# Phase B expert weight loads: separate completion semaphores for the two weight matrices, and paced issue of the ring refills

A Trainium2 kernel in raw Bass for eight cores, reviewed for correctness before it was run.

## The reference

~~~python
import numpy as np
import jax
import jax.numpy as jnp
def _softmax(x, axis=-1):
    return jax.nn.softmax(x, axis=axis)
def _gelu(x):
    return jax.nn.gelu(x, approximate=True)
def _silu(x):
    return jax.nn.silu(x)
def _sigmoid(x):
    return jax.nn.sigmoid(x)
def _layernorm(x, axis=-1, eps=1e-5):
    m = jnp.mean(x, axis=axis, keepdims=True)
    v = jnp.var(x, axis=axis, keepdims=True)
    return (x - m) / jnp.sqrt(v + eps)
def _scatter_add(tgt, idx, src, axis=0):
    return tgt.at[idx].add(src)
def _segment_sum(src, seg, n):
    return jax.ops.segment_sum(src, seg, n)
kernel_name = 'mk_seq_preln_d1_jaxref_1024_1d2050'
def setup_inputs(seed: int = 0):
    np.random.seed(seed)
    _w = jnp.asarray
    def _L0_attn_setup():
        import jax, jax.numpy as jnp
        import numpy as np
        import math
        from functools import partial
        N_HEAD = 16
        CHUNK = 64
        key = jax.random.key(seed)
        ks = jax.random.split(key, 5)
        B, T, D = (4, 4096, 1024)
        s = 0.02
        return {'x': jax.random.normal(ks[0], (B, T, D), jnp.float32), 'Wq': jax.random.normal(ks[1], (D, D), jnp.float32) * s, 'Wk': jax.random.normal(ks[2], (D, D), jnp.float32) * s, 'Wv': jax.random.normal(ks[3], (D, D), jnp.float32) * s, 'Wo': jax.random.normal(ks[4], (D, D), jnp.float32) * s, 'alpha_raw': jnp.zeros((1, N_HEAD, 1, 1), jnp.float32), 'beta_raw': jnp.zeros((1, N_HEAD, 1, 1), jnp.float32)}
    _L0_attn_in = _L0_attn_setup()
    def _L0_ffn_setup():
        import jax, jax.numpy as jnp
        import numpy as np
        DM, NE, ES, ESZ = (1024, 16, 4, 64)
        BATCH, SEQ = (8, 2048)
        key = jax.random.key(seed)
        k = jax.random.split(key, 5)
        scale = 0.02
        return {'x': jax.random.normal(k[0], (BATCH, SEQ, DM), dtype=jnp.float32), 'controller': jax.random.normal(k[1], (DM, NE, ES), dtype=jnp.float32) * scale, 'f1': jax.random.normal(k[2], (DM, NE, ES, ESZ), dtype=jnp.float32) * scale, 'f2': jax.random.normal(k[3], (NE, ES, ESZ, DM), dtype=jnp.float32) * scale, 'bias': jax.random.normal(k[4], (NE, ES, ESZ), dtype=jnp.float32) * scale}
    _L0_ffn_in = _L0_ffn_setup()
    _d = {
        "L0_attn_x": _L0_attn_in["x"],
        "L0_attn_Wq": _L0_attn_in["Wq"],
        "L0_attn_Wk": _L0_attn_in["Wk"],
        "L0_attn_Wv": _L0_attn_in["Wv"],
        "L0_attn_Wo": _L0_attn_in["Wo"],
        "L0_attn_alpha_raw": _L0_attn_in["alpha_raw"],
        "L0_attn_beta_raw": _L0_attn_in["beta_raw"],
        "L0_ffn_controller": _L0_ffn_in["controller"],
        "L0_ffn_f1": _L0_ffn_in["f1"],
        "L0_ffn_f2": _L0_ffn_in["f2"],
        "L0_ffn_bias": _L0_ffn_in["bias"],
    }
    _x0 = _d["L0_attn_x"]
    _d["L0_attn_x"] = jax.random.normal(jax.random.fold_in(jax.random.key(seed), 1), (16, 2048, 1024), dtype=_x0.dtype)
    del _x0
    return _d
def reference(L0_attn_x, L0_attn_Wq, L0_attn_Wk, L0_attn_Wv, L0_attn_Wo, L0_attn_alpha_raw, L0_attn_beta_raw, L0_ffn_controller, L0_ffn_f1, L0_ffn_f2, L0_ffn_bias):
    def _L0_attn_ref(x, Wq, Wk, Wv, Wo, alpha_raw, beta_raw):
        import jax, jax.numpy as jnp
        import numpy as np
        import math
        from functools import partial
        N_HEAD = 16
        CHUNK = 64
        B, T, D = x.shape
        H, C = (N_HEAD, CHUNK)
        DH = D // H
        N = T // C
        def proj(W):
            return (x @ W.T).reshape(B, T, H, DH).transpose(0, 2, 1, 3)
        q = proj(Wq)
        k = proj(Wk)
        v = proj(Wv)
        k = k / jnp.maximum(jnp.linalg.norm(k, axis=-1, keepdims=True), 1e-12)
        alpha = jax.nn.sigmoid(alpha_raw) * 0.5
        beta = jax.nn.sigmoid(beta_raw) * 2.0
        def chunks(a):
            return a.reshape(B, H, N, C, DH).transpose(2, 0, 1, 3, 4)
        qc_all, kc_all, vc_all = (chunks(q), chunks(k), chunks(v))
        mask = jnp.triu(jnp.ones((C, C), bool), 1)
        scale = 1.0 / math.sqrt(DH)
        def t_step(M, kv):
            k_t, v_t = kv
            Mk = jnp.einsum('bhde,bhe->bhd', M, k_t)
            forget = Mk[..., :, None] * k_t[..., None, :]
            write = v_t[..., :, None] * k_t[..., None, :]
            return (M - alpha * forget + beta * write, None)
        def chunk_step(M, qkv):
            qi, ki, vi = qkv
            scores = jnp.einsum('bhid,bhjd->bhij', qi, ki) * scale
            scores = jnp.where(mask, -jnp.inf, scores)
            attn = jax.nn.softmax(scores, axis=-1)
            attn_out = jnp.einsum('bhij,bhjd->bhid', attn, vi)
            mem_out = jnp.einsum('bhid,bhde->bhie', qi, M)
            chunk_out = attn_out + 0.1 * mem_out
            kv = (jnp.moveaxis(ki, 2, 0), jnp.moveaxis(vi, 2, 0))
            M, _ = jax.lax.scan(t_step, M, kv)
            return (M, chunk_out)
        M0 = jnp.zeros((B, H, DH, DH), x.dtype)
        _, outs = jax.lax.scan(chunk_step, M0, (qc_all, kc_all, vc_all))
        out = outs.transpose(1, 0, 3, 2, 4).reshape(B, T, D)
        return out @ Wo.T
    def _L0_ffn_ref(x, controller, f1, f2, bias):
        import jax, jax.numpy as jnp
        import numpy as np
        DM, NE, ES, ESZ = (1024, 16, 4, 64)
        BATCH, SEQ = (8, 2048)
        ne = controller.shape[1]
        d = x.shape[-1]
        grouped = x.reshape(x.shape[:-2] + (-1, ne, d))
        logits = jnp.einsum('...btd,des->...btes', grouped, controller)
        tie = jnp.linspace(0.0, 1e-06, ne, dtype=logits.dtype).reshape(ne, 1, 1)
        logits = logits + tie
        perm = (logits == jnp.max(logits, axis=-3, keepdims=True)).astype(x.dtype)
        sel = jnp.einsum('...btd,...btes->...besd', grouped, perm)
        inner = jax.nn.relu(jnp.einsum('...besd,desf->...besf', sel, f1) + bias)
        inter = jnp.einsum('...besf,esfd->...besd', inner, f2)
        out = jnp.einsum('...besd,...btes->...btd', inter, perm)
        return out.reshape(x.shape)
    x = L0_attn_x
    x = x + _L0_attn_ref(_layernorm(x, axis=-1), L0_attn_Wq, L0_attn_Wk, L0_attn_Wv, L0_attn_Wo, L0_attn_alpha_raw, L0_attn_beta_raw)
    x = x + _L0_ffn_ref(_layernorm(x, axis=-1), L0_ffn_controller, L0_ffn_f1, L0_ffn_f2, L0_ffn_bias)
    return x
~~~

## The kernel before

This version passed the check below.

Parts that the change does not touch are left out, as marked.

~~~python
import numpy as np
from contextlib import ExitStack
import concourse.bass as bass
import concourse.mybir as mybir
from concourse.bass_utils import run_bass_kernel_spmd
F32 = mybir.dt.float32
BF16 = mybir.dt.bfloat16
AF = mybir.ActivationFunctionType
ALU = mybir.AluOpType
AX = mybir.AxisListType.X
NCORE = 8
TC = 4096
D = 1024
NH = 16
NT = 32
NCONST = 16 * 14
PREP = 13
NY = 8
NR = 10
NPRE = 4
class Signal:
    def __init__(self, sem):
        self.sem = sem
        self.n = 0
    def on(self, ins, by=1):
        ins.then_inc(self.sem, by)
        self.n += by
        return self.n
def hrow(h):
    return (h % 2) * 8 + h // 2
def build_nc():
    nc = bass.Bass("TRN2", target_bir_lowering=False)
    ap = {}
    def din(name, shape):
        ap[name] = nc.dram_tensor(name, shape, F32, kind="ExternalInput").ap()
        return ap[name]
    x_h = din("x", [TC, D])
    wq_h = din("wqT", [D, D])
# ... lines 39 to 53 left out
    out_h = nc.dram_tensor("out", [TC, D], F32, kind="ExternalOutput").ap()
    x1_d = nc.dram_tensor("x1d", [TC, D], BF16, kind="Internal").ap()
    f1_d = nc.dram_tensor("f1d", [4096, D], BF16, kind="Internal").ap()
    f2_d = nc.dram_tensor("f2d", [4096, D], BF16, kind="Internal").ap()
    with ExitStack() as ctx:
        def sb(stack, name, shape, dt=BF16):
            return stack.enter_context(nc.sbuf_tensor(name, shape, dt))
        def ps(stack, name, shape, dt=F32):
            return stack.enter_context(nc.psum_tensor(name, shape, dt))
        def sem(name):
            return ctx.enter_context(nc.semaphore(name))
# ... lines 65 to 81 left out
        phase_b(nc, ctx, sb, ps, sem, locals())
    return nc
def choice_load(y, env, n):
    y.dma_start(out=env["y_sb"][n % NY], in_=env["x1_d"][n * 128:n * 128 + 128, :]).then_inc(env["s_yx"][n % NY], 16)
# ... lines 86 to 109 left out
def phase_a(nc, ctx, sb, ps, sem, env):
# ... lines 111 to 113 left out
    tie_sb, ctrl_sb, bias_sb, gmask_sb = env["tie_sb"], env["ctrl_sb"], env["bias_sb"], env["gmask_sb"]
    f1_d, f2_d, f1_h, f2_h = env["f1_d"], env["f2_d"], env["f1_h"], env["f2_h"]
    s_ident = sem("s_ident")
    s_const = sem("s_const")
# ... lines 118 to 134 left out
    s_kraw = sem("s_kraw")
    s_v = sem("s_v")
    s_q = sem("s_q")
    s_tq = sem("s_tq")
# ... lines 139 to 155 left out
    s_pw = sem("s_pw")
    s_w = sem("s_w")
    s_ph = sem("s_ph")
    s_h = sem("s_h")
# ... lines 160 to 175 left out
    with ExitStack() as pa:
# ... lines 177 to 204 left out
        A = [sb(pa, f"A{k}", [128, 1024]) for k in range(5)]
        AI = [sb(pa, f"AI{k}", [128, 1024]) for k in range(6)]
        B = [sb(pa, f"B{k}", [128, 1024]) for k in range(5)]
        W = [sb(pa, f"W{k}", [128, 1024]) for k in range(2)]
        Wf = sb(pa, "Wf", [128, 1024])
        RHS = sb(pa, "RHS", [128, 1024])
# ... lines 211 to 213 left out
        PT = [sb(pa, f"PT{b}", [128, 1024]) for b in range(2)]
# ... lines 215 to 228 left out
        def heads(ap):
            return ap.rearrange("p (h c) -> p h c", c=64)
        def by_mask(m):
            return m[:, :].unsqueeze(1).broadcast_to([128, 16, 64])
        def home(h, s, k):
            return s if h % 2 == 0 or k % 2 == 0 else 1 - s
        def xbuf(t):
            return x_sb[(t + 3) % 7]
        def sync(y):
            def load_x(t, part):
# ... lines 239 to 249 left out
            for i in range(0, NT + 3):
                if i + 3 < NT:
                    y.wait_ge(s_v, 2 * i + 1)
                    if i > 3:
                        y.wait_ge(s_x1, 2 * (i - 3))
                    load_x(i + 3, 0)
                    y.wait_ge(s_v, 2 * i + 2)
                    load_x(i + 3, 1)
                    y.wait_ge(s_q, 2 * i + 1)
# ... lines 259 to 272 left out
        def pool(g):
# ... lines 274 to 293 left out
            def cast(u, part):
                if not 0 <= u < NT:
                    return
                w_h, w_d = (f1_h, f1_d) if part < 4 else (f2_h, f2_d)
                r, c = u * 128 + part % 4 // 2 * 64, part % 2 * 512
                g.dma_start(out=w_d[r:r + 64, c:c + 512], in_=w_h[r:r + 64, c:c + 512]).then_inc(s_cast, 16)
# ... lines 300 to 343 left out
        def act(s):
# ... lines 345 to 358 left out
            def v_half(i, hf):
                s.wait_ge(s_pv, 2 * i + hf + 1)
                s.copy(v_tm[i % 3][:, hf * 512:hf * 512 + 512], (psD0, psD1)[hf][:, :]).then_inc(s_v, 1)
            def q_half(i, hf):
                s.wait_ge(s_pq, 2 * i + hf + 1)
# ... lines 364 to 427 left out
        def pe(t):
# ... lines 429 to 454 left out
            def x_turn(i):
                t.wait_ge(s_xn, i + 1)
                if i > 0:
                    t.wait_ge(s_v, 2 * i - 1)
                for kc in range(8):
                    ins = t.transpose(psT[:, kc * 128:(kc + 1) * 128], xn_tm[:, kc * 128:(kc + 1) * 128], ident_bf[:])
                ins.then_inc(s_tx, 1)
            def q_part(i, hf, lo, hi):
                if hf == 1:
                    t.wait_ge(s_v, 2 * i + 2)
                elif i + 1 < NT:
                    t.wait_ge(s_xfm, i + 2)
                else:
                    t.wait_ge(s_v, 2 * i + 1)
                for kc in range(lo, hi):
                    ins = t.matmul((psD0, psD1)[hf][:, :], xn_fm[i % 2][:, kc * 128:(kc + 1) * 128],
# ... lines 471 to 536 left out
            def factor(u, k):
                if 6 * u + k > 0:
                    t.wait_ge(s_w, 6 * u + k)
                t.wait_ge(s_ai, 6 * u + k + 1)
                for h in range(NH):
# ... lines 542 to 549 left out
            def state_h(e):
                t.wait_ge(s_w, 6 * e + 6)
                t.wait_ge(s_rhs, e + 1)
                t.wait_ge(s_o, e + 1)
# ... lines 554 to 592 left out
            def o_value(u, s, h):
                p, hr = (h % 2) * 64, hrow(h)
                c = s * 512 + (h // 2) * 64
                return t.matmul(psY[p:p + 64, c:c + 64], v_tm[u % 3][s * 64:s * 64 + 64, h * 64:h * 64 + 64],
                                Pn[s * 64:s * 64 + 64, hr * 64:hr * 64 + 64],
                                start=False, stop=True, tile_position=(s * 64, p), skip_group_check=True)
# ... lines 599 to 698 left out
        def dve(v):
# ... lines 700 to 703 left out
                    v.wait_ge(s_ln, 2 * t)
                v.bn_stats(bst[:, 0:6], xt[:, 0:512]).then_inc(s_stat, 1)
                v.bn_stats(bst[:, 6:12], xt[:, 512:1024]).then_inc(s_stat, 1)
                v.wait_ge(s_stat, 3 * t + 2)
                v.bn_aggr(mv[:, 0:2], bst[:, 0:12]).then_inc(s_stat, 1)
            def normal(t):
                v.wait_ge(s_ln, 2 * t + 2)
                if t > 0:
                    v.wait_ge(s_tx, t)
                v.tensor_scalar(xn_tm[:], xbuf(t)[:], mv[:, 0:1], rstd[:, 1:2],
                                ALU.subtract, ALU.mult).then_inc(s_xn, 1)
            def plus_eye(u, k):
                if k == 0:
                    v.wait_ge(s_mask, 2 * u + 1)
                else:
                    v.wait_ge(s_a, 4 * u + k)
                v.tensor_tensor(heads(AI[k][:, :]), heads(A[k][:, :]), by_mask(eye2), ALU.add).then_inc(s_ai, 1)
            def factor(u, k):
                v.wait_ge(s_pw, 6 * u + k + 1)
                v.tensor_copy((Wf if k == 5 else W[k % 2])[:], psW[:, 0:1024]).then_inc(s_w, 1)
            def x1_half(e, hf):
                if hf == 0:
                    if e > 1:
                        v.wait_ge(s_x1st[e % 2], 32 * (e // 2))
                v.wait_ge(s_pwo, 2 * e + hf + 1)
                v.tensor_add(x1_sb[e % 2][:, hf * 512:hf * 512 + 512], xbuf(e)[:, hf * 512:hf * 512 + 512],
                             (psD0, psD1)[hf][:, :]).then_inc(s_x1, 1)
            prep = Signal(s_prep)
            prep.on(v.memset(ones3[:], 1.0))
            prep.on(v.memset(cst[:, 0:1], 1e-5))
            stats(0)
            normal(0)
            prep.on(v.memset(onesblk[:], 0.0))
            prep.on(v.memset(H_sb[:], 0.0))
            prep.on(v.memset(M_sb[:], 0.0))
            zero = prep.on(v.memset(Ms_sb[:], 0.0))
            v.wait_ge(s_prep, zero)
            prep.on(v.memset(onesblk[0:64, 0:64], 1.0))
            prep.on(v.memset(onesblk[64:128, 64:128], 1.0))
            for i in range(-1, NT + 3):
                u, e = i - 2, i - 3
                proj = 0 <= i < NT
                solve = 0 <= u < NT
                ends = 0 <= e < NT
                if ends:
                    v.wait_ge(s_pa, 5 * e + 5)
                    v.tensor_tensor(heads(AI[5][:, :])[:, :, 0:32], heads(psX)[:, :, 0:32],
                                    eye2[:, 0:32].unsqueeze(1).broadcast_to([128, 16, 32]), ALU.add).then_inc(s_ai, 1)
                    factor(e, 3)
                    factor(e, 4)
                    factor(e, 5)
                if solve:
                    plus_eye(u, 0)
                    plus_eye(u, 1)
                if ends:
                    v.wait_ge(s_ph, e + 1)
                    v.tensor_add(H_sb[:], H_sb[:], psY).then_inc(s_h, 1)
                if proj:
                    v.wait_ge(s_sq, i + 1)
                    v.reduce_sum(kss[:, :].unsqueeze(2), heads(sq_sb[:, :]), axis=AX).then_inc(s_kss, 1)
                    v.wait_ge(s_kss, i + 1)
                    v.tensor_scalar_max(kss[:], kss[:], 1e-24).then_inc(s_kmax, 1)
                if solve:
                    plus_eye(u, 2)
                if ends:
                    v.wait_ge(s_pm, e + 1)
                    if e > 0:
                        v.wait_ge(s_ms, e)
                    v.tensor_add(M_sb[:], M_sb[:], psY).then_inc(s_m, 1)
                if i + 1 < NT:
                    v.wait_ge(s_tx, i + 2)
                    v.tensor_copy(xn_fm[(i + 1) % 2][:], psT).then_inc(s_xfm, 1)
                if solve:
                    v.wait_ge(s_pkh, u + 1)
                    v.tensor_add(RHS[:, :].rearrange("p (b a c) -> p b a c", b=2, a=8),
                                 v_tm[u % 3][:, :].rearrange("p (a b c) -> p b a c", a=8, b=2),
                                 psY.rearrange("p (b a c) -> p b a c", b=2, a=8)).then_inc(s_rhs, 1)
                if i + 2 < NT:
                    stats(i + 2)
                if solve:
                    plus_eye(u, 3)
                    factor(u, 0)
                if i + 2 < NT:
                    normal(i + 2)
                if proj:
                    v.wait_ge(s_tk, i + 1)
                    v.tensor_copy(k_fm[i % 3][:], psT).then_inc(s_kfm, 1)
                if solve:
                    factor(u, 1)
                if i == -1:
                    v.wait_ge(s_esig, 1)
                    plus = prep.on(v.tensor_scalar_add(ab_sb[:, :], ab_sb[:, :], 1.0))
                    v.wait_ge(s_prep, plus)
                    sig = prep.on(v.reciprocal(ab_sb[:, :], ab_sb[:, :]))
                    v.wait_ge(s_prep, sig)
                    prep.on(v.tensor_scalar_mul(nega[:], ab_sb[:, 0:8], -0.5))
                    prep.on(v.tensor_scalar_mul(b01[:], ab_sb[:, 8:16], 0.2))
                    v.wait_ge(s_const, NCONST)
                    prep.on(v.tensor_copy(heads(AI[5][:, :]), by_mask(eye2)))
                    assert prep.n == PREP
                if solve:
                    factor(u, 2)
                if proj:
                    v.wait_ge(s_tq, i + 1)
                    v.tensor_copy(q_fm[i % 3], psT1).then_inc(s_qfm, 1)
                if i == NT + 2:
                    choice_norm(v, env, 0)
                    choice_norm(v, env, 1)
                    choice_stats(v, env, 2)
                if ends:
                    x1_half(e, 0)
                if i == NT + 1:
                    choice_stats(v, env, 0)
                if i == NT + 2:
                    choice_stats(v, env, 3)
                if ends:
                    x1_half(e, 1)
                if solve:
                    plus_eye(u, 4)
                if i == NT + 1:
                    choice_stats(v, env, 1)
                if i == NT + 2:
                    choice_norm(v, env, 2)
                    choice_norm(v, env, 3)
        with nc.Block() as block:
            block.gpsimd(pool)
            block.sync(sync)
            block.scalar(act)
            block.tensor(pe)
            block.vector(dve)
def phase_b(nc, ctx, sb, ps, sem, env):
    x1_d, out_h = env["x1_d"], env["out_h"]
    f1_d, f2_d = env["f1_d"], env["f2_d"]
    ident_bf, ones3, y_sb = env["ident_bf"], env["ones3"], env["y_sb"]
    s_x, s_stat, s_ln, s_y = env["s_yx"], env["s_ystat"], env["s_yln"], env["s_y"]
    tie_sb, ctrl_sb, bias_sb, gmask_sb = env["tie_sb"], env["ctrl_sb"], env["bias_sb"], env["gmask_sb"]
    s_ty = sem("b_ty")
    s_yf = sem("b_yf")
    s_log = sem("b_log")
    s_max = sem("b_max")
    s_perm = sem("b_perm")
    s_tp = sem("b_tp")
    s_permT = sem("b_permT")
    s_psel = sem("b_psel")
    s_tps = sem("b_tps")
    s_pselT = sem("b_pselT")
    s_pg = sem("b_pg")
    s_ga = sem("b_ga")
    s_gv = sem("b_gv")
    s_w = [sem(f"b_w{r}") for r in range(NR)]
    s_pf1 = sem("b_pf1")
    s_relu = sem("b_relu")
    s_pf2 = sem("b_pf2")
    s_iv = sem("b_iv")
    s_ia = sem("b_ia")
    s_xs = [sem(f"b_xs{b}") for b in range(4)]
    s_pt = sem("b_pt")
    s_sv = sem("b_sv")
    s_sa = sem("b_sa")
    s_psc = sem("b_psc")
    s_outf = sem("b_outf")
    s_out = [sem(f"b_out{b}") for b in range(3)]
    with ExitStack() as pb:
        R = sb(pb, "R", [128, 65536])
        ring = sb(pb, "ring", [128, NR * 2048])
        pselT_sb = sb(pb, "pselT_sb", [128, 4096])
        yf_sb = [sb(pb, f"yf{b}", [128, 1024]) for b in range(2)]
        psel_sb = [sb(pb, f"psel{b}", [128, 256]) for b in range(3)]
        perm_sb = sb(pb, "perm_sb", [64, 128])
        permT_sb = sb(pb, "permT_sb", [128, 64])
        mx_sb = sb(pb, "mx_sb", [64, 8], F32)
        inner_sb = [sb(pb, f"inner{b}", [128, 128]) for b in range(2)]
        P = [ps(pb, f"P{b}", [128, 1024]) for b in range(4)]
        psYT = P[2][:, 0:512].bitcast(BF16)
        psL = P[2][0:64, 512:640]
        psPT = P[3][:, 512:1024].bitcast(BF16)[:, 0:64]
        psST = P[3][:, 0:512].bitcast(BF16)[:, 0:256]
        psF = [P[3][:, 0:128], P[3][:, 512:640]]
        rows_ps = [P[2][:, 0:512].bitcast(BF16), P[2][:, 512:1024].bitcast(BF16),
                   P[3][:, 0:512].bitcast(BF16), P[3][:, 512:1024].bitcast(BF16)]
        log3 = psL.rearrange("p (a b) -> p a b", b=16)
        xs_sb = [ring[:, 4096 + b * 1024:5120 + b * 1024] for b in range(4)]
        outf_sb = [ring[:, 8192 + b * 2048:10240 + b * 2048].bitcast(F32) for b in range(3)]
        rows_sb = [ring[:, 14336 + k * 1024:15360 + k * 1024] for k in range(4)]
        R_tile = R[:, :].rearrange("p (cb l h r) -> p cb l h r", cb=16, l=16, h=2)
        R_expert = R[:, :].rearrange("p (c b t e g) -> p c b t e g", c=8, b=2, t=32, e=32)
        def place(e):
            return R_expert[:, :, e // 32, :, e % 32, :]
        def half_tiles(ap):
            return ap.rearrange("p (c t g) -> p c t g", c=4, t=32)
        def gather_place(n, q):
            return R_tile[:, 4 * q:4 * q + 4, n % 16, :, :].rearrange("p cb h r -> p h cb r")
        def gathered_ps(q):
            return P[q % 2][:, 0:1024].rearrange("p (h cb r) -> p h cb r", h=2, cb=4)
        def w1(p):
            return ring[:, (p % NR) * 2048:(p % NR) * 2048 + 1024]
        def w2(p):
            return ring[:, (p % NR) * 2048 + 1024:(p % NR) * 2048 + 2048]
        def landed(m):
            p = m % 32
            return 32 * (m // 32 * ((31 - p % NR) // NR + 1) + p // NR + 1)
        def sync(y):
            def load_y(n):
                if n >= NY:
                    y.wait_ge(s_pg, 4 * (n - NY + 1))
                choice_load(y, env, n)
            def load_pair(m):
                p = m % 32
                if p >= NR:
                    y.wait_ge(s_pf2, 2 * (m - NR + 1))
                y.dma_start(out=w1(p), in_=f1_d[p * 128:p * 128 + 128, :]).then_inc(s_w[p % NR], 16)
                y.dma_start(out=w2(p), in_=f2_d[p * 128:p * 128 + 128, :]).then_inc(s_w[p % NR], 16)
            def load_xs(n):
                if n % 16 >= 4:
                    y.wait_ge(s_outf, n - 3)
                y.dma_start(out=xs_sb[n % 4], in_=x1_d[n * 128:n * 128 + 128, :]).then_inc(s_xs[n % 4], 16)
            def store(n):
                y.wait_ge(s_outf, n + 1)
                y.dma_start(out=out_h[n * 64:n * 64 + 64, :], in_=outf_sb[n % 3][0:64, :]).then_inc(s_out[n % 3], 16)
                y.dma_start(out=out_h[2048 + n * 64:2048 + n * 64 + 64, :],
                            in_=outf_sb[n % 3][64:128, :]).then_inc(s_out[n % 3], 16)
            for n in range(6, NY):
                load_y(n)
            for half in range(2):
                if half > 0:
                    for b in range(3):
                        y.wait_ge(s_out[b], 32 * ((15 - b) // 3 + 1))
                for k in range(NR):
                    load_pair(32 * half + k)
                    if NY + k < 16:
                        load_y(16 * half + NY + k)
                for p in range(NR, 32):
                    load_pair(32 * half + p)
                    if half == 0 and 16 <= p < 16 + NPRE:
                        load_y(p)
                y.wait_ge(s_pf2, 2 * (32 * half + 24))
                for tl in range(4):
                    load_xs(16 * half + tl)
                for tl in range(16):
                    store(16 * half + tl)
                    if tl + 4 < 16:
                        load_xs(16 * half + tl + 4)
                    if half == 0 and 2 <= tl < 2 + NY - NPRE:
                        load_y(16 + NPRE + tl - 2)
            for b in range(3):
                y.wait_ge(s_out[b], 32 * ((31 - b) // 3 + 1))
        def pool(g):
            def select(n):
                g.wait_ge(s_permT, n + 1)
                if n > 2:
                    g.wait_ge(s_pg, 4 * (n - 2))
                    g.wait_ge(s_tps, n - 2)
                g.tensor_tensor(psel_sb[n % 3][:, :].rearrange("p (e g) -> p e g", g=4),
                                permT_sb[:, :].unsqueeze(2).broadcast_to([128, 64, 4]),
                                gmask_sb[:, :].unsqueeze(1).broadcast_to([128, 64, 4]),
                                ALU.mult).then_inc(s_psel, 1)
            for half in range(2):
                for j in range(16):
                    select(16 * half + j)
        def act(s):
            def gathered(n, q):
                s.wait_ge(s_pg, 4 * n + q + 1)
                h = 1 if q == 3 else 2
                s.copy(gather_place(n, q)[:, 0:h, :, :], gathered_ps(q)[:, 0:h, :, :]).then_inc(s_ga, 1)
            def relu(m):
                s.wait_ge(s_pf1, m + 1)
                if m > 1:
                    s.wait_ge(s_pf2, 2 * (m - 1))
                s.activation(inner_sb[m % 2][:], psF[m % 2], AF.Relu,
                             bias=bias_sb[:, m % 32:m % 32 + 1]).then_inc(s_relu, 1)
            for half in range(2):
                for j in range(-2, 18):
                    n = 16 * half + j
                    if 0 <= j - 2:
                        gathered(n - 2, 0)
                        gathered(n - 2, 1)
                        gathered(n - 2, 2)
                    if NPRE <= j + 4 < 16:
                        choice_ln(s, env, n + 4)
                    if 0 <= j - 2:
                        gathered(n - 2, 3)
                relu(32 * half)
                for p in range(32):
                    m = 32 * half + p
                    if p + 1 < 32:
                        relu(m + 1)
                    for hf in range(2):
                        u = 2 * m + hf
                        s.wait_ge(s_pf2, u + 1)
                        s.copy(place(2 * p + 1)[:, 4 * hf:4 * hf + 4, :, :],
                               half_tiles(P[u % 3][:, 512:1024])).then_inc(s_ia, 1)
                    if half == 0 and 17 <= p < 17 + 3 * NPRE and p % 3 == 2:
                        choice_ln(s, env, 16 + (p - 17) // 3)
                for tl in range(16):
                    n = 16 * half + tl
                    for k in (1, 3):
                        s.wait_ge(s_pt, 4 * n + k + 1)
                        s.copy(rows_sb[k], rows_ps[k]).then_inc(s_sa, 1)
        def pe(t):
            def y_turn(n):
                t.wait_ge(s_y, n + 1)
                if n > 0:
                    t.wait_ge(s_yf, n)
                for c in range(8):
                    ins = t.transpose(psYT[:, c * 128:(c + 1) * 128], y_sb[n % NY][:, c * 128:(c + 1) * 128], ident_bf[:])
                ins.then_inc(s_ty, 1)
            def logits(n):
                t.wait_ge(s_yf, n + 1)
                if n > 0:
                    t.wait_ge(s_perm, n)
                for c in range(8):
                    t.matmul(psL, ctrl_sb[:, c * 64:(c + 1) * 64], yf_sb[n % 2][:, c * 128:(c + 1) * 128],
                             start=(c == 0), stop=False)
                t.matmul(psL, ones3[:], tie_sb[:], start=False, stop=True).then_inc(s_log, 1)
            def perm_turn(n):
                t.wait_ge(s_perm, n + 1)
                if n > 0:
                    t.wait_ge(s_permT, n)
                t.transpose(psPT, perm_sb[:], ident_bf[0:64, 0:64]).then_inc(s_tp, 1)
            def psel_turn(n):
                t.wait_ge(s_psel, n + 1)
                if n > 0:
                    t.wait_ge(s_pselT, n)
                for b in range(2):
                    ins = t.transpose(psST[:, b * 128:(b + 1) * 128], psel_sb[n % 3][:, b * 128:(b + 1) * 128],
                                      ident_bf[:])
                ins.then_inc(s_tps, 1)
            def gather(n, q):
                if 4 * n + q > 1:
                    t.wait_ge(s_ga, 4 * n + q - 1)
                if n > 0 and q == 1:
                    t.wait_ge(s_gv, n)
                for cc in range(2):
                    for h in range(2):
                        ins = t.matmul(P[q % 2][:, h * 512 + cc * 256:h * 512 + cc * 256 + 256],
                                       y_sb[n % NY][h * 64:h * 64 + 64, (2 * q + cc) * 128:(2 * q + cc) * 128 + 128],
                                       psel_sb[n % 3][h * 64:h * 64 + 64, :],
                                       start=True, stop=True, tile_position=(h * 64, 0))
                ins.then_inc(s_pg, 1)
            def layer1(m):
                t.wait_ge(s_w[m % 32 % NR], landed(m))
                if m > 1:
                    t.wait_ge(s_relu, m - 1)
                for c in range(8):
                    for j in range(2):
                        ins = t.matmul(psF[m % 2][j * 64:j * 64 + 64, :],
                                       w1(m % 32)[:, c * 128 + j * 64:c * 128 + j * 64 + 64],
                                       place(2 * (m % 32) + j)[:, c, :, :],
                                       start=(c == 0), stop=(c == 7), tile_position=(0, j * 64))
                ins.then_inc(s_pf1, 1)
            def layer2(m, hf):
                u = 2 * m + hf
                if hf == 0:
                    t.wait_ge(s_relu, m + 1)
                if u > 2:
                    t.wait_ge(s_iv, u - 2)
                    t.wait_ge(s_ia, u - 2)
                for c in range(4):
                    for j in range(2):
                        ins = t.matmul(P[u % 3][:, j * 512 + c * 128:j * 512 + c * 128 + 128],
                                       w2(m % 32)[j * 64:j * 64 + 64, (4 * hf + c) * 128:(4 * hf + c) * 128 + 128],
                                       inner_sb[m % 2][j * 64:j * 64 + 64, :],
                                       start=True, stop=True, tile_position=(j * 64, 0))
                ins.then_inc(s_pf2, 1)
            def rows(n, k):
                if n % 16 > 0:
                    if k % 2 == 0:
                        t.wait_ge(s_sv, 2 * (n - 1) + k // 2 + 1)
                    else:
                        t.wait_ge(s_sa, 2 * (n - 1) + k // 2 + 1)
                for c in range(8):
                    ins = t.transpose(rows_ps[k][:, c * 128:(c + 1) * 128],
                                      R_tile[:, 2 * c + k // 2, n % 16, k % 2, :], ident_bf[:])
                ins.then_inc(s_pt, 1)
            def scatter(n, b):
                t.wait_ge(s_sv, 2 * n + b + 1)
                t.wait_ge(s_sa, 2 * n + b + 1)
                if b == 0 and n > 1:
                    t.wait_ge(s_outf, n - 1)
                for f in range(2):
                    for h in range(2):
                        col = (n % 16) * 256 + b * 128 + h * 64
                        ins = t.matmul(P[n % 2][h * 64:h * 64 + 64, f * 512:f * 512 + 512], pselT_sb[:, col:col + 64],
                                       rows_sb[2 * b + h][:, f * 512:f * 512 + 512],
                                       start=(b == 0), stop=(b == 1), tile_position=(0, h * 64))
                if b == 1:
                    ins.then_inc(s_psc, 1)
            for half in range(2):
                if half > 0:
                    t.wait_ge(s_sv, 32 * half)
                    t.wait_ge(s_sa, 32 * half)
                for j in range(-2, 18):
                    n = 16 * half + j
                    if half > 0 and j == 2:
                        t.wait_ge(s_outf, 16 * half)
                    if 0 <= j - 2:
                        gather(n - 2, 0)
                    if j + 2 < 16:
                        y_turn(n + 2)
                    if 0 <= j - 2:
                        gather(n - 2, 1)
                    if 0 <= j + 1 < 16:
                        logits(n + 1)
                    if 0 <= j - 2:
                        gather(n - 2, 2)
                    if 0 <= j < 16:
                        perm_turn(n)
                    if 0 <= j - 1 < 16:
                        psel_turn(n - 1)
                    if 0 <= j - 2:
                        gather(n - 2, 3)
                t.wait_ge(s_ga, 4 * 16 * (half + 1))
                t.wait_ge(s_gv, 16 * (half + 1))
                t.wait_ge(s_pselT, 16 * (half + 1))
                layer1(32 * half)
                for p in range(32):
                    m = 32 * half + p
                    if p + 1 < 32:
                        layer1(m + 1)
                    layer2(m, 0)
                    layer2(m, 1)
                t.wait_ge(s_iv, 64 * (half + 1))
                t.wait_ge(s_ia, 64 * (half + 1))
                rows(16 * half, 0)
                rows(16 * half, 1)
                for tl in range(16):
                    n = 16 * half + tl
                    for b in range(2):
                        if b == 0:
                            rows(n, 2)
                            rows(n, 3)
                        elif tl + 1 < 16:
                            rows(n + 1, 0)
                            rows(n + 1, 1)
                        scatter(n, b)
        def dve(v):
            def add_x1(n):
                v.wait_ge(s_psc, n + 1)
                v.wait_ge(s_xs[n % 4], 16 * (n // 4 + 1))
                if n > 2:
                    v.wait_ge(s_out[n % 3], 32 * (n // 3))
                v.tensor_add(outf_sb[n % 3], xs_sb[n % 4], P[n % 2][:, 0:1024]).then_inc(s_outf, 1)
            for half in range(2):
                for j in range(-2, 18):
                    n = 16 * half + j
                    if NPRE <= j + 3 < 16:
                        choice_norm(v, env, n + 3)
                    if j + 2 < 16:
                        v.wait_ge(s_ty, n + 3)
                        v.tensor_copy(yf_sb[n % 2][:], psYT).then_inc(s_yf, 1)
                    if NPRE <= j + 4 < 16:
                        choice_stats(v, env, n + 4)
                    if 0 <= j + 1 < 16:
                        v.wait_ge(s_log, n + 2)
                        v.reduce_max(mx_sb[:, :].unsqueeze(2), log3, axis=AX).then_inc(s_max, 1)
                        v.wait_ge(s_max, n + 2)
                        if n + 1 > 0:
                            v.wait_ge(s_tp, n + 1)
                        v.tensor_tensor(perm_sb[:, :].rearrange("p (a b) -> p a b", b=16), log3,
                                        mx_sb[:, :].unsqueeze(2).broadcast_to([64, 8, 16]),
                                        ALU.is_equal).then_inc(s_perm, 1)
                    if 0 <= j < 16:
                        v.wait_ge(s_tp, n + 1)
                        if n > 0:
                            v.wait_ge(s_psel, n)
                        v.tensor_copy(permT_sb[:], psPT).then_inc(s_permT, 1)
                    if 0 <= j - 1 < 16:
                        v.wait_ge(s_tps, n)
                        v.tensor_copy(pselT_sb[:, ((n - 1) % 16) * 256:((n - 1) % 16) * 256 + 256],
                                      psST).then_inc(s_pselT, 1)
                    if 0 <= j - 2:
                        v.wait_ge(s_pg, 4 * (n - 2) + 4)
                        v.tensor_copy(gather_place(n - 2, 3)[:, 1, :, :], gathered_ps(3)[:, 1, :, :]).then_inc(s_gv, 1)
                for p in range(32):
                    m = 32 * half + p
                    for hf in range(2):
                        u = 2 * m + hf
                        v.wait_ge(s_pf2, u + 1)
                        v.tensor_copy(place(2 * p)[:, 4 * hf:4 * hf + 4, :, :],
                                      half_tiles(P[u % 3][:, 0:512])).then_inc(s_iv, 1)
                    if half == 0 and 16 <= p < 16 + 3 * NPRE and p % 3 == 1:
                        choice_stats(v, env, 16 + (p - 16) // 3)
                    if half == 0 and 18 <= p < 18 + 3 * NPRE and p % 3 == 0:
                        choice_norm(v, env, 16 + (p - 18) // 3)
                for tl in range(16):
                    n = 16 * half + tl
                    for k in (0, 2):
                        v.wait_ge(s_pt, 4 * n + k + 1)
                        v.tensor_copy(rows_sb[k], rows_ps[k]).then_inc(s_sv, 1)
                        if tl > 0 and k == 2:
                            add_x1(n - 1)
                add_x1(16 * half + 15)
# ... lines 1196 to 1201 left out
def _in_parts(a, n):
    parts = []
    for _ in range(n):
        parts.append((a.view(np.uint32) & np.uint32(0xFFFF0000)).view(np.float32))
        a = a - parts[-1]
    return parts
def _consts():
    ident = np.eye(128, dtype=np.float32)
# ... lines 1210 to 1212 left out
    tie = np.tile(np.linspace(0.0, 1e-6, 16, dtype=np.float32), 8)
    tie = np.stack(_in_parts(tie, 3))
    gmask = (np.arange(128)[:, None] % 64 // 16 == np.arange(4)[None, :]).astype(np.float32)
    return ident, maskj, masklo, maskup, tie, gmask
def _by_parity(raw):
    r = np.asarray(raw, np.float32).reshape(8, 2)
    return np.ascontiguousarray(np.repeat(r.T, 64, axis=0))
def kernel(L0_attn_x, L0_attn_Wq, L0_attn_Wk, L0_attn_Wv, L0_attn_Wo,
           L0_attn_alpha_raw, L0_attn_beta_raw,
# ... lines 1222 to 1245 left out
    for c in range(NCORE):
        out[2 * c:2 * c + 2] = np.asarray(res.results[c]["out"], np.float32).reshape(2, 2048, D)
    return out
~~~

## The change

Each ring slot in phase B receives two DMAs, one for the first-layer weights and one for the second-layer weights, and so far both counted on one semaphore. The change gives the second-layer load its own semaphore per slot, `s_v`, so that each count follows a single transfer. The sync engine then paces the refills: a first-layer load goes out once the second-layer load two pairs back has landed, and a second-layer load once the previous pair's first-layer load has landed. This limits how many weight transfers are in flight together, and PE still starts a pair only when both halves are in SBUF.

~~~diff
--- before.py
+++ after.py
@@ -850,8 +850,9 @@
     s_pg = sem("b_pg")
     s_ga = sem("b_ga")
     s_gv = sem("b_gv")
     s_w = [sem(f"b_w{r}") for r in range(NR)]
+    s_v = [sem(f"b_v{r}") for r in range(NR)]
     s_pf1 = sem("b_pf1")
     s_relu = sem("b_relu")
     s_pf2 = sem("b_pf2")
     s_iv = sem("b_iv")
@@ -900,9 +901,9 @@
         def w2(p):
             return ring[:, (p % NR) * 2048 + 1024:(p % NR) * 2048 + 2048]
         def landed(m):
             p = m % 32
-            return 32 * (m // 32 * ((31 - p % NR) // NR + 1) + p // NR + 1)
+            return 16 * (m // 32 * ((31 - p % NR) // NR + 1) + p // NR + 1)
         def sync(y):
             def load_y(n):
                 if n >= NY:
                     y.wait_ge(s_pg, 4 * (n - NY + 1))
@@ -910,10 +911,13 @@
             def load_pair(m):
                 p = m % 32
                 if p >= NR:
                     y.wait_ge(s_pf2, 2 * (m - NR + 1))
+                    y.wait_ge(s_v[(p - 2) % NR], landed(m - 2))
                 y.dma_start(out=w1(p), in_=f1_d[p * 128:p * 128 + 128, :]).then_inc(s_w[p % NR], 16)
-                y.dma_start(out=w2(p), in_=f2_d[p * 128:p * 128 + 128, :]).then_inc(s_w[p % NR], 16)
+                if p >= NR:
+                    y.wait_ge(s_w[(p - 1) % NR], landed(m - 1))
+                y.dma_start(out=w2(p), in_=f2_d[p * 128:p * 128 + 128, :]).then_inc(s_v[p % NR], 16)
             def load_xs(n):
                 if n % 16 >= 4:
                     y.wait_ge(s_outf, n - 3)
                 y.dma_start(out=xs_sb[n % 4], in_=x1_d[n * 128:n * 128 + 128, :]).then_inc(s_xs[n % 4], 16)
@@ -1041,8 +1045,9 @@
                                        start=True, stop=True, tile_position=(h * 64, 0))
                 ins.then_inc(s_pg, 1)
             def layer1(m):
                 t.wait_ge(s_w[m % 32 % NR], landed(m))
+                t.wait_ge(s_v[m % 32 % NR], landed(m))
                 if m > 1:
                     t.wait_ge(s_relu, m - 1)
                 for c in range(8):
                     for j in range(2):
~~~

## The check

The check is the build for the chip, then a run in the instruction-level simulator with its race detector on. The run must end, and the outputs must be finite and agree with the reference within bounds. The ways it can end:

A. it passes
B. a data race: two accesses to the same memory (SBUF, PSUM or DRAM) that nothing orders, a PSUM bank conflict among them
C. a semaphore race: a wait that different increments can meet, or an increment or clear that is not ordered with a wait and can change what the wait sees
D. deadlock or hang: instructions wait on each other for ever, whether the build finds the cycle, the simulator stops, or the run times out
E. NaN or inf turns up in an output or on the way
F. wrong values: finite, but they differ from the reference by more than the check allows
G. a read of memory that was never written or still holds another tile's data, or an access out of bounds
H. the build refuses the kernel: no space, an operand or instruction that the hardware rules do not allow, or a check of the builder such as low-precision accumulation
I. the chip stops the program with an error

## The review, before the run

**Counts.** `landed(m)` now uses 16 per load instead of 32, and each of `s_w[r]` and `s_v[r]` gets 16 per pair. Slots 0 and 1 hold four pairs per half (0, 10, 20, 30 and 1, 11, 21, 31). Slots 2 to 9 hold three. The expression `(31 - p % NR) // NR + 1` gives 4, 4 and 3 accordingly.
- For p=10 of half 1 (m=42), `landed` is 16*(4+1+1)=96. Slot 0 has by then been loaded four times in half 0 and twice in half 1, which is 6*16=96.
- For m=31, slot 1, it is 16*(0+3+1)=64, again exact.
- No use of `s_w` as a 32-step count remains in the visible phase B code.

**Weights read by PE.** `layer1(m)` waits on both `s_w[...]` and `s_v[...]`. `layer2(m, hf)` has no wait of its own for `w2`, but it follows `layer1(m)` on the same engine. Both weight reads are therefore ordered after their DMAs. Had the `s_v` wait been omitted, `w2` would be a race; the line is there.

**Slot reuse.** A refill at p >= NR waits `s_pf2 >= 2*(m-NR+1)`. That means both layer-2 halves of m-NR are complete, and PE had waited on both semaphores before them. Neither the read nor the previous DMA write of that slot can overlap the new write.
- The first ten loads of half 1 follow the `s_out` waits. These transitively cover the rows, the xs tiles and the output tiles that share the ring.
- `xs_sb` covers slots 2 and 3, whose last pairs are 22 and 23. The wait `s_pf2 >= 2*(32*half+24)` covers them, and PE's waits on `s_w` and `s_v` cover the DMA writes.

**Semaphore ambiguity.** The Trainium skill's page "DMA: Bandwidth & Descriptors" warns that two transfers in flight on one semaphore can fill each other's count. Here each semaphore has one transfer outstanding at a time, because within a half the next increment of slot r comes ten pairs later, behind `s_pf2`, and across halves it comes behind the `s_out` waits. Sync's own waits on that semaphore precede that increment in program order, and PE's waits precede it through `s_pf2`, or through `s_out` across halves.

**New waits on sync.** This place deserves the least trust, since sync also issues the y, xs and output transfers.
- At p=10 it waits on `s_v[8]` for pair 8 (16) and `s_w[9]` for pair 9 (16). Both were issued in the `range(NR)` loop.
- At p=12 it waits on `s_v[0] >= 32`, which is pair 10, issued two calls earlier.
- At p=31 it waits on pair 29's `w2` and pair 30's `w1`, both already issued.
- The index never crosses a half, because p-2 >= 8.

Every target is a DMA that sync has already issued and that completes without further help from sync. No cycle with PE can arise. The waits that `load_y` takes on `s_pg` are unchanged.

**Names.** `s_v` in `phase_b` is local and shadows nothing used there; `s_sv`, `s_gv` and `s_iv` are distinct. The phase A `s_v` belongs to another function. The `b_v{r}` names are new among the names shown.

**Resources.** Ten semaphores are added. Phase B goes from about 40 to 50, and phase A's declaration region is about 60 lines. Allowing for lists among those lines and for the shared semaphores, the total is roughly 130 to 160. That is below the 256 on the core, of which some are reserved; the 256 is stated in the Trainium skill's "Trainium Kernel Development and Optimization". Some declarations are not visible, so a small doubt remains. SBUF and PSUM allocation are unchanged.

**Numerics and layout.** DMA sources, destinations, matmuls and dtypes are the same as in the passing version, so values cannot move.

Chances: A 95%, B 1%, C 1%, D 1%, E 0%, F 0%, G 0%, H 2%, I 0%.

Forecast: A

## The result

The version passed the check. It also gave the right result on a Trainium2 chip.

## An earlier try

An earlier version of this change failed with a semaphore race:

~~~text
SemaphoreRace: SP (I-31151) waits for semaphore $200 b_w9 >= 16, which can be met by SP (I-31146) (incremented it to 16) and also by SP (I-31147) (incremented it to 32): on hardware the wait may pass after either.
~~~

From that version to this one:

~~~diff
--- before.py
+++ after.py
@@ -845,18 +845,19 @@
     s_tp = sem("b_tp")
     s_permT = sem("b_permT")
     s_psel = sem("b_psel")
     s_tps = sem("b_tps")
     s_pselT = sem("b_pselT")
     s_pg = sem("b_pg")
     s_ga = sem("b_ga")
     s_gv = sem("b_gv")
     s_w = [sem(f"b_w{r}") for r in range(NR)]
+    s_v = [sem(f"b_v{r}") for r in range(NR)]
     s_pf1 = sem("b_pf1")
     s_relu = sem("b_relu")
     s_pf2 = sem("b_pf2")
     s_iv = sem("b_iv")
     s_ia = sem("b_ia")
     s_xs = [sem(f"b_xs{b}") for b in range(4)]
     s_pt = sem("b_pt")
     s_sv = sem("b_sv")
     s_sa = sem("b_sa")
@@ -895,33 +896,33 @@
             return R_tile[:, 4 * q:4 * q + 4, n % 16, :, :].rearrange("p cb h r -> p h cb r")
         def gathered_ps(q):
             return P[q % 2][:, 0:1024].rearrange("p (h cb r) -> p h cb r", h=2, cb=4)
         def w1(p):
             return ring[:, (p % NR) * 2048:(p % NR) * 2048 + 1024]
         def w2(p):
             return ring[:, (p % NR) * 2048 + 1024:(p % NR) * 2048 + 2048]
         def landed(m):
             p = m % 32
-            return 32 * (m // 32 * ((31 - p % NR) // NR + 1) + p // NR + 1)
+            return 16 * (m // 32 * ((31 - p % NR) // NR + 1) + p // NR + 1)
         def sync(y):
             def load_y(n):
                 if n >= NY:
                     y.wait_ge(s_pg, 4 * (n - NY + 1))
                 choice_load(y, env, n)
             def load_pair(m):
                 p = m % 32
                 if p >= NR:
                     y.wait_ge(s_pf2, 2 * (m - NR + 1))
-                    y.wait_ge(s_w[(p - 2) % NR], landed(m - 2))
+                    y.wait_ge(s_v[(p - 2) % NR], landed(m - 2))
                 y.dma_start(out=w1(p), in_=f1_d[p * 128:p * 128 + 128, :]).then_inc(s_w[p % NR], 16)
                 if p >= NR:
-                    y.wait_ge(s_w[(p - 1) % NR], landed(m - 1) - 16)
-                y.dma_start(out=w2(p), in_=f2_d[p * 128:p * 128 + 128, :]).then_inc(s_w[p % NR], 16)
+                    y.wait_ge(s_w[(p - 1) % NR], landed(m - 1))
+                y.dma_start(out=w2(p), in_=f2_d[p * 128:p * 128 + 128, :]).then_inc(s_v[p % NR], 16)
             def load_xs(n):
                 if n % 16 >= 4:
                     y.wait_ge(s_outf, n - 3)
                 y.dma_start(out=xs_sb[n % 4], in_=x1_d[n * 128:n * 128 + 128, :]).then_inc(s_xs[n % 4], 16)
             def store(n):
                 y.wait_ge(s_outf, n + 1)
                 y.dma_start(out=out_h[n * 64:n * 64 + 64, :], in_=outf_sb[n % 3][0:64, :]).then_inc(s_out[n % 3], 16)
                 y.dma_start(out=out_h[2048 + n * 64:2048 + n * 64 + 64, :],
                             in_=outf_sb[n % 3][64:128, :]).then_inc(s_out[n % 3], 16)
@@ -1039,18 +1040,19 @@
                 for cc in range(2):
                     for h in range(2):
                         ins = t.matmul(P[q % 2][:, h * 512 + cc * 256:h * 512 + cc * 256 + 256],
                                        y_sb[n % NY][h * 64:h * 64 + 64, (2 * q + cc) * 128:(2 * q + cc) * 128 + 128],
                                        psel_sb[n % 3][h * 64:h * 64 + 64, :],
                                        start=True, stop=True, tile_position=(h * 64, 0))
                 ins.then_inc(s_pg, 1)
             def layer1(m):
                 t.wait_ge(s_w[m % 32 % NR], landed(m))
+                t.wait_ge(s_v[m % 32 % NR], landed(m))
                 if m > 1:
                     t.wait_ge(s_relu, m - 1)
                 for c in range(8):
                     for j in range(2):
                         ins = t.matmul(psF[m % 2][j * 64:j * 64 + 64, :],
                                        w1(m % 32)[:, c * 128 + j * 64:c * 128 + j * 64 + 64],
                                        place(2 * (m % 32) + j)[:, c, :, :],
                                        start=(c == 0), stop=(c == 7), tile_position=(0, j * 64))
                 ins.then_inc(s_pf1, 1)
~~~

## Which parts matter

Each of these was run through the same check:

- the change without its part at lines 914 to 915 (from `y.dma_start(out=w1(p), in_=f1_d[p * 128:p * 128 + 128, :]).then_inc(s_`) of the kernel before: deadlocked ("DeadlockException: Deadlock detected! / simulate(): machine quiescent with 5 timeline(s) still parked — deadlock: /   core 0 I-31044: parked on SemWait { wait: SyncWait { sync_type: semaphore, id: 184, ant_name: Some("b_permT"), wait_mode: sem_ge_imm, wait_value: Some(17), wait_reg: None }, receive_overhead_ns: 8 }")
- the change without its part at lines 1045 to 1045 (from `if m > 1:`) of the kernel before: failed with a data race ("RaceCondition: Single-core race (core 0) / READ(ring) without proper synchronization with prior op WRITE(ring) that updates b_v1 to 64, but this READ only waited on b_v1 >= 48. The prior op is SDMA packets on HWDGE queue of SP (qSPDynamicHW) engines 0,1,2,3,4,5,6,7,8,9,10,11,12,13,14,15 (#275 on engine 0). / Prior Instruction I-31265 :  SP DMACopy out=[dt.bfloat16@ring_set+3072:[[20480, 128], [1, 1024]]] in=[dt.bfloat16@f2d_set+4063232:[[1024, 128], [1, 1024]]] queue=qSPDynamicHW mode=Copy oob_is_err=True cce_op=AluOpType.bypass single_packet=False ant_d")

## Why

The change holds because each `s_w` and `s_v` semaphore now counts one transfer at a time, and PE waits on the exact total of both.

**One wait, one meaning.** The earlier try kept both loads of a slot on `s_w` and paced the second with `y.wait_ge(s_w[(p - 1) % NR], landed(m - 1) - 16)`.
- At m=10 in half 0, `landed(9)` was 32, so sync waited for `b_w9 >= 16`.
- Pair 9 had two transfers already issued in the `range(NR)` loop, and both increment `b_w9`.
- The tool said the wait "can be met by" the increment to 16 "and also by" the increment to 32. The author could not know which load had landed.

In this version w1 counts on `s_w` and w2 on `s_v`. `landed` uses 16, so `b_w9 >= 16` has only w1 of pair 9 behind it. The next increment of slot 9 belongs to pair 19. It is issued later on sync and waits for `s_pf2 >= 20`, which follows PE's own waits for pair 9.

**Reads of w2.** `layer2` has no DMA wait; it relies on `t.wait_ge(s_v[m % 32 % NR], landed(m))` in `layer1`, earlier on PE. The run without that line failed with a data race.
- Source offset 4063232 is 31 * 128 * 1024, so the write is w2 of pair 31. Ring offset 3072 is the second half of slot 1.
- Slot 1 takes pairs 1, 11, 21 and 31 in half 0, so 64 is the count after pair 31.
- The read was covered only to 48, which is `landed(21)`. By the code, sync waits for that value at p=23, and PE can inherit it through later w1 loads.
- By the code, the reader is `layer2(31, ...)`. No `layer1` of a later pair precedes it in half 0, because of `if p + 1 < 32`. That fits the last pair being the one reported. By the semaphore waits alone earlier pairs are not covered either: `layer1(m + 1)` waits for a w1 load that stands behind pair m-1's w2, not pair m's. Why earlier pairs were not named first is not shown.

**Waits and increments move together.** The run without the part at lines 914 to 915 goes back, as the line numbers place it, to two loads on `s_w` and nothing on `s_v`. In code order:
- PE ends half 0's gather phase and reaches `layer1(0)`, which waits for `s_v[0] >= 16`. No engine raises it.
- ACT's `relu(0)` waits for `s_pf1`. DVE's first expert copy and sync's `load_pair(10)` wait for `s_pf2`. All of these come from PE.
- Pool has finished 16 selects and waits in `select(16)` for `s_permT >= 17`, which DVE raises only after half 0's expert loop.

The tool reports five parked timelines and prints the Pool-shaped one, `b_permT` at 17. The other four are read from the code.

**No cycle from pacing.** Sync's new waits name pair m-2's w2 and pair m-1's w1. Both were issued earlier by sync itself, so they need nothing further from it.

**Small slips.** Leaving the factor 32 in `landed` would make `layer1(0)` wait for 32 on `s_w[0]`. Slot 0's next load stands behind `s_pf2`, which PE raises later, so it should deadlock (not run).

**Not settled.** No run drops only the two pacing waits. The version before passed without them, so they are not shown to matter for correctness. Nothing shown measures speed.

## On a chip

This version also gave the right result on a Trainium2 chip, so the simulator pass does not stand alone. Neither result settles whether the pacing makes the kernel faster, nor how the transfers overlap in other runs. This rests on the reported result and the code.

## The review in hindsight

The forecast was right. The step that decided it was "each semaphore has one transfer outstanding at a time", joined with the check that the next increment of a slot comes, within a half, ten pairs later behind `s_pf2`. The first of these is what the earlier try lacked: both loads of a pair could be outstanding on one semaphore. The remark "Had the `s_v` wait been omitted, `w2` would be a race" was confirmed by the run without that line.

One estimate stays open. The review put the total at "roughly 130 to 160" semaphores. The tool messages give id 184 to `b_permT` and 200 to `b_w9`, which fits consecutive ids in declaration order. On that reading `b_v0` to `b_v9` take 201 to 210, and the last phase B semaphore lands near 227. That fits below 256, with 28 ids above it. Where the ids start is not shown, so the number of semaphores in use remains open.

## What to carry to other kernels

When a wait is added on part of a semaphore's count, list every transfer in flight that can raise that semaphore. If two can, a partial value does not say which one landed, and telling them apart takes a semaphore for each, or a wait for the first before the second is issued. When a semaphore is split, change the increments, the target formula and every consumer's wait together: here a wait without its increment deadlocked, and an increment without its wait drew a data race, reported on the last pair's read. Check the wait for every trip, the last included, where no later transfer's wait comes before the read.
